# A change to a kernel

A Trainium2 kernel in raw Bass. Each change is traced through the code before it is run; then its result is given, and at the end why.

## The inputs

From the reference program:

~~~python
kernel_name = 'mk_adj_preln_d2_adj_r2_c40eba'
_drawn_inputs = setup_inputs
def setup_inputs(seed: int=0):
    np.random.seed(seed)
    _w = jnp.asarray
    def _rec_inputs():
        import jax
        import jax.numpy as jnp
        _gk = jax.random.key(seed)
        x = -0.0002037 + 1 * jax.random.normal(jax.random.fold_in(_gk, 1), (5000, 128), jnp.float32)
        _a = jax.random.bernoulli(jax.random.fold_in(_gk, 2), 0.0032, (5000, 5000))
        _af = _a.astype(jnp.float32)
        adj = _af
        return (x, adj)
    x, adj = _rec_inputs()
    def _L0_gnn_setup():
        import jax, jax.numpy as jnp
        import numpy as np
        N = 5000
        F = 128
        C = 16
        AL = 0.1
        EPS = 1e-12
        key = jax.random.key(seed)
        k1, k2, k3, k4 = jax.random.split(key, 4)
        A = (jax.random.uniform(k1, (N, N)) > 0.99).astype(jnp.float32)
        x = jax.random.normal(k2, (N, F), dtype=jnp.float32)
        h0 = jax.random.normal(k3, (N, F), dtype=jnp.float32)
        labels = jax.random.randint(k4, (N,), 0, C)
        y = jax.nn.one_hot(labels, C, dtype=jnp.float32)
        return {'input': x, 'A': A, 'h0': h0, 'y': y}
    _L0_gnn_all = _L0_gnn_setup()
    _L0_gnn_in = {k: v for k, v in _L0_gnn_all.items() if k in ('h0', 'y')}
    del _L0_gnn_all
    def _L1_gnn_setup():
        import jax, jax.numpy as jnp
        import numpy as np
        N = 4096
        D = 128
        ALPHA = 0.2
        NEG_INF = -9000000000000000.0
        key = jax.random.key(seed)
        k1, k2, k3, k4, k5, k6 = jax.random.split(key, 6)
        inputs = jax.random.normal(k1, (N, D), dtype=jnp.float32)
        adj = (jax.random.uniform(k2, (N, N)) < 32.0 / N).astype(jnp.float32)
        adj = jnp.maximum(adj, jnp.eye(N, dtype=jnp.float32))
        cmt_weight = jax.random.uniform(k3, (N, 1), dtype=jnp.float32)
        W = jax.random.normal(k4, (D, D), dtype=jnp.float32) * (1.0 / np.sqrt(D))
        a1 = jax.random.normal(k5, (D, 1), dtype=jnp.float32) * 0.1
        a2 = jax.random.normal(k6, (D, 1), dtype=jnp.float32) * 0.1
        return {'inputs': inputs, 'adj': adj, 'cmt_weight': cmt_weight, 'W': W, 'a1': a1, 'a2': a2}
    _L1_gnn_all = _L1_gnn_setup()
    _L1_gnn_in = {k: v for k, v in _L1_gnn_all.items() if k in ('cmt_weight', 'W', 'a1', 'a2')}
    del _L1_gnn_all
    return {'x': x, 'adj': adj, 'L0_gnn_h0': _L0_gnn_in['h0'], 'L0_gnn_y': _L0_gnn_in['y'], 'L1_gnn_cmt_weight': _L1_gnn_in['cmt_weight'], 'L1_gnn_W': _L1_gnn_in['W'], 'L1_gnn_a1': _L1_gnn_in['a1'], 'L1_gnn_a2': _L1_gnn_in['a2']}
def setup_inputs(seed=0):
    import zlib
    import numpy as np
    out = dict(_drawn_inputs(seed))
    spreads = {}
    factors = {'L1_gnn_a1': 3.676}
    for name, (base, spread) in spreads.items():
        noise = np.random.default_rng([zlib.crc32(name.encode()), seed]).standard_normal(out[name].shape)
        drawn = base * np.exp(spread * noise) if base else spread * noise
        out[name] = jnp.asarray(drawn.astype(out[name].dtype))
    for name, factor in factors.items():
        out[name] = (out[name] * factor).astype(out[name].dtype)
    return out
~~~

## The kernel

This version passes the check below. Parts that the changes do not touch are left out, as marked.

~~~python
from contextlib import ExitStack
import concourse.bass as bass
from concourse import mybir
ALU = mybir.AluOpType
ACT = mybir.ActivationFunctionType
F32 = mybir.dt.float32
F16 = mybir.dt.float16
BF16 = mybir.dt.bfloat16
U8 = mybir.dt.uint8
AX = mybir.AxisListType
RMAX = bass.bass_isa.ReduceOp.max
P = 128
N = 5000
F = 128
C = 16
GROUPS = 10
GR = N // GROUPS
T = 4
ST = (GR - P) // (T - 1)
DUP = P - ST
NT = GROUPS * T
GW = T * P
HALF = GROUPS // 2
SLOTS = 5
EPS = 1e-5
L1_EPS = 1e-12
H_SCALE = 1024.0
B_SCALE = 16384.0
SLOPE = 0.2
MIX = 0.9
PAIRS = NT // 2
FIRST = 2 * T
EARLY = NT - T
EARLY_PAIRS = 2
TAIL = (range(0, T - 1), range(T - 1, T))
NEG_ACT = (5,9,13)
F1 = F + 1
TW = 2 * F1 + 1
HT_STEPS, WH_STEPS = (26, 28), (30, 32)
def graph_layers(nc, x, adj, h0, y, w, a1, a2, out, spill, f1_dram):
    with ExitStack() as ctx:
        def sb(name, shape, dt=F32):
            return ctx.enter_context(nc.sbuf_tensor(name, shape, dt))
        def sem(name):
            return ctx.enter_context(nc.semaphore(name))
# ... lines 46 to 60 left out
        def at(lo, n, dt=F32):
            v = arena[:, lo:lo + n]
            return v if dt == F32 else v.bitcast(dt)
        hm = at(0, NT * TW, F16).rearrange("p (k c) -> p k c", k=NT)
        wh = at(0, NT * TW).rearrange("p (k c) -> p k c", k=NT)[:, :, F1:TW]
# ... lines 66 to 79 left out
        mpos = at(14968, 2048, BF16).rearrange("p (s j c) -> p s j c", s=4, j=2)
        mneg = at(17016, 2048, BF16).rearrange("p (s j c) -> p s j c", s=4, j=2)
        raw = [v.rearrange("p (t h c) -> p t h c", t=T, h=2)
               for v in (stage[:, :], at(19064, T * 2 * F1))]
        hsb = at(19064, P)
        f1t = [at(12408 + P * i, P) for i in range(2)]
        bcol, dcol, bwc, dwc, sc, ac, cc = (at(20096 + NT * i, NT) for i in range(7))
        mw = at(20416, P)
        pm, gm, sm, hs1 = at(20550, 2), at(20554, 2), at(20558, 8), at(20568, 1)
        f12 = at(20620, 2 * NT)
        f1c, f2c = f12[:, 0:NT], f12[:, NT:2 * NT]
        hsum, top, nf2 = at(20700, 3 * GROUPS), at(20730, 2 * GROUPS), at(20750, NT)
        sums_a = stage[:, 0:T * (F + F1)].rearrange("p (t c) -> p t c", t=T)
        num = raw[0][:, :, 0, :]
        zs = stage[:, :].rearrange("p (t m c) -> p t m c", t=T, m=2)
        ps = ctx.enter_context(nc.psum_tensor("ps", [P, 8, 512], F32))
        bT = [ps[:, b, :].bitcast(BF16)[:, 0:GW] for b in (0, 1)]
        bP = ps[:, 1, :]
        bY = [ps[:, b, :] for b in (2, 3)]
        acc_a = ps[:, 4:8, 0:F + F1]
        acc_b = ps[:, :, 0:2 * F1].rearrange("p (t m) c -> p t m c", m=2)
        x_in = [sem(f"x_in{g}") for g in range(GROUPS)]
        y_in, w_in = sem("y_in"), sem("w_in")
        const_set, ident_set, identb_set = sem("const_set"), sem("ident_set"), sem("identb_set")
        dve_step, pool_step = sem("dve_step"), sem("pool_step")
        yt_raw, yt_set = sem("yt_raw"), sem("yt_set")
        wT_raw, wT_set, wa_raw, wx_set = sem("wT_raw"), sem("wT_set"), sem("wa_raw"), sem("wx_set")
        stats_set, var_set, std_set = sem("stats_set"), sem("var_set"), sem("std_set")
        za_set, za_split, h_set = sem("za_set"), sem("za_split"), sem("h_set")
        h0_in, h0_added = sem("h0_in"), sem("h0_added")
        adj_in = [sem(f"adj_in{i}") for i in range(SLOTS)]
        blk_t, blk_y = sem("blk_t"), sem("blk_y")
        mask_set, g_set = sem("mask_set"), sem("g_set")
        group_done, staged_a, summed_a = sem("group_done"), sem("staged_a"), sem("summed_a")
        x1_set, spilled = sem("x1_set"), sem("spilled")
        var1_set, std1_set, zb_set = sem("var1_set"), sem("std1_set"), sem("zb_set")
        ht_raw, ht_set, wh_raw, wh_out = sem("ht_raw"), sem("ht_set"), sem("wh_raw"), sem("wh_out")
        hs_set, f1t_raw, f1t_set, f1_out, f1_in = (
            sem("hs_set"), sem("f1t_raw"), sem("f1t_set"), sem("f1_out"), sem("f1_in"))
        hsb_set, mean_raw, mw_set = sem("hsb_set"), sem("mean_raw"), sem("mw_set")
        pm_set, gm_set, sm_set, bd_set = sem("pm_set"), sem("gm_set"), sem("sm_set"), sem("bd_set")
        row_set, ac_set, bw_set = sem("row_set"), sem("ac_set"), sem("bw_set")
        zx_set, zx_hi, xm_set = sem("zx_set"), sem("zx_hi"), sem("xm_set")
        neg_step = sem("neg_step")
        reloaded, v_set = sem("reloaded"), sem("v_set")
        mp_set, mn_set, m_used = sem("mp_set"), sem("mn_set"), sem("m_used")
        tile_done, evac, fin = sem("tile_done"), sem("evac"), sem("fin")
        none_set, mean_in, rec_b = sem("none_set"), sem("mean_in"), sem("rec_b")
        relu_set, stage_free = sem("relu_set"), sem("stage_free")
        prep, top_set = sem("prep"), sem("top_set")
        out_ready, out_done = sem("out_ready"), sem("out_done")
        dve_turn, f12_set = sem("dve_turn"), sem("f12_set")
        def rows(src, row0, width, col0=0, ncols=None):
            v = src[bass.ds(row0, GR), :] if not isinstance(row0, int) else src[row0:row0 + GR, :]
            return bass.AP(tensor=v.tensor, offset=v.offset + col0,
                           ap=[[width, P], [ST * width, T], [1, ncols or width]])
        def of_turn(q):
            return (q + HALF) % GROUPS
        def dsn(i, n):
            return slice(i, i + n) if isinstance(i, int) else bass.ds(i, n)
        def one(v, i):
            return v[:, dsn(i, 1)].rearrange("p k c -> p (k c)")
        block = ctx.enter_context(nc.Block())
        @block.sync
        def _(sp):
            def load_f1(q):
                flat = f1_dram[of_turn(q) * T:(of_turn(q) + 1) * T, :]
                sp.dma_start(f1b[:, q % HALF * GW:(q % HALF + 1) * GW],
                             bass.AP(tensor=flat.tensor, offset=flat.offset, ap=[[0, P], [1, GW]])
                             ).then_inc(f1_in, 16)
            for g in range(GROUPS):
                sp.dma_start(xs[:, g * T:(g + 1) * T, :], rows(x, g * GR, F)).then_inc(x_in[g], 16)
            for g in range(GROUPS):
                if g:
                    sp.wait_ge(h0_added, g)
                else:
                    sp.wait_ge(h_set, GROUPS)
                sp.dma_start(h0buf, rows(h0, g * GR, F)).then_inc(h0_in, 16)
# ... lines 158 to 174 left out
            for q in range(GROUPS):
# ... lines 176 to 180 left out
                    sp.wait_ge(reloaded, (q + 1) * 16)
                if q == HALF - 1:
                    done = range(HALF)
                elif q >= HALF:
                    done = (q,)
                else:
                    done = ()
                for d in done:
                    sp.wait_ge(out_ready, d + (len(TAIL) if d == GROUPS - 1 else 1))
                    g = (d + HALF) % GROUPS
                    o = out[g * GR:(g + 1) * GR, :]
                    sp.dma_start(bass.AP(tensor=o.tensor, offset=o.offset,
                                         ap=[[F, ST], [ST * F, T], [1, F]]),
                                 xs[0:ST, g * T:(g + 1) * T, :]).then_inc(out_done, 16)
                    sp.dma_start(out[g * GR + T * ST:(g + 1) * GR, :], xs[ST:P, g * T + T - 1, :]
                                 ).then_inc(out_done, 16)
            sp.wait_ge(out_done, 16 * 2 * GROUPS)
        @block.gpsimd
        def _(pool):
            nc.gpsimd.memset(ident[:], 0.0).then_inc(pool_step, 1)
            nc.gpsimd.memset(identb[:], 0.0).then_inc(pool_step, 1)
            nc.gpsimd.memset(const[:, 0:1], EPS).then_inc(const_set, 1)
            nc.gpsimd.memset(const[:, 1:2], -2.0).then_inc(const_set, 1)
            pool.wait_ge(pool_step, 2)
            for i, done in ((ident, ident_set), (identb, identb_set)):
                nc.gpsimd.affine_select(out=i[:], in_=i[:], compare_op=ALU.not_equal, fill=1.0,
                                        base=0, pattern=[[-1, P]], channel_multiplier=1).then_inc(done, 1)
            nc.gpsimd.memset(const[:, 3:4], 1.0).then_inc(const_set, 1)
            pool.wait_ge(x_in[4], 16)
            def load(g, i):
                pool.dma_start(abuf[:, i % SLOTS], rows(adj, g * GR, N, i * GR, GR)
                               ).then_inc(adj_in[i % SLOTS], 16)
            def add_parts(p):
                pool.wait_ge(staged_a, p * 2 + 2)
                nc.gpsimd.tensor_tensor(sums_a[:, :, 0:F], sums_a[:, :, 0:F], sums_a[:, :, F1:F + F1],
                                        ALU.add).then_inc(summed_a, 1)
            def low_h(c):
                pool.wait_ge(za_split, 2 * c + 2)
                hg = hm[:, c * T:(c + 1) * T]
                nc.gpsimd.tensor_tensor(hg[:, :, F1:F + F1], za[:, c % 2], hg[:, :, 0:F], ALU.subtract
                                        ).then_inc(h_set, 1)
            for i in range(SLOTS):
                load(0, i)
            low_h(0)
            for i in range(GROUPS):
                if i + 1 < GROUPS:
                    low_h(i + 1)
                pool.wait_ge(blk_t, (i + 1) * T)
                load(0 if i + SLOTS < GROUPS else 1, (i + SLOTS) % GROUPS)
            add_parts(0)
            with pool.Fori(1, GROUPS - 1) as g:
                for i in range(GROUPS):
                    pool.wait_ge(blk_t, g * NT + (i + 1) * T)
                    load(g if i + SLOTS < GROUPS else g + 1, (i + SLOTS) % GROUPS)
                add_parts(g)
            for i in range(SLOTS):
                pool.wait_ge(blk_t, (GROUPS - 1) * NT + (i + 1) * T)
                load(GROUPS - 1, i + SLOTS)
            add_parts(GROUPS - 1)
            for i in range(2):
                pool.wait_ge(pm_set, i + 1)
                nc.gpsimd.partition_all_reduce(gm[:, i:i + 1], pm[:, i:i + 1], P, RMAX).then_inc(gm_set, 1)
            pool.wait_ge(bw_set, 1)
            for c in range(GROUPS):
                if c:
                    pool.wait_ge(xm_set, c)
                nc.gpsimd.tensor_tensor(
                    zs[:, :, 1, :], wh[:, c * T:(c + 1) * T, 0:F1],
# ... lines 249 to 251 left out
        def _(pe):
            pe.wait_ge(ident_set, 1)
            pe.wait_ge(y_in, 16 * T)
            for g in range(GROUPS):
                if g >= 2:
                    pe.wait_ge(yt_set, g - 1)
                for t in range(T):
                    last = nc.tensor.transpose(ps[0:C, g % 2, t * P:(t + 1) * P],
                                               ystage[:, g * T + t, :], ident[:])
                last.then_inc(yt_raw, 1)
            pe.wait_ge(w_in, 48)
            nc.tensor.transpose(ps[:, 4, 0:F], wraw, ident[:]).then_inc(wT_raw, 1)
            pe.wait_ge(wT_set, 1)
            nc.tensor.matmul(ps[:, 5, 0:2], wT, araw, start=True, stop=True).then_inc(wa_raw, 1)
            def fill(g, k, lead=False):
                i = k // T
                if k % T == 0:
                    pe.wait_ge(adj_in[i % SLOTS], g * (16 * GROUPS // SLOTS) + 16 * (i // SLOTS + 1))
                if not lead:
                    pe.wait_ge(mask_set, g * NT + (k - 1))
                for t in range(T):
                    c = ST * (k % T)
                    last = nc.tensor.transpose(bT[k % 2][:, t * P:(t + 1) * P],
                                               abuf[:, i % SLOTS, t, c:c + P], identb[:])
                last.then_inc(blk_t, 1)
            def labels(g, k):
                nc.tensor.matmul(bY[k % 2], yt[0:C, k * P:(k + 1) * P], yt[0:C, dsn(g * GW, GW)],
                                 start=True, stop=True).then_inc(blk_y, 1)
            def add(g, k, first):
                if first and k % T == 0:
                    pe.wait_ge(h_set, k // T + 1)
                pe.wait_ge(g_set, g * NT + (k + 1))
                for t in range(T):
                    if k == 0 and not first and t % 2 == 0:
                        pe.wait_ge(staged_a, g * 2 + (t // 2 - 1))
                    last = nc.tensor.matmul(acc_a[:, t, :], gbuf[:, k % 4, t * P:(t + 1) * P],
                                            hm[:, k, 0:F + F1], start=(k == 0), stop=(k == NT - 1))
                    if k == NT - 1 and t % 2:
                        last.then_inc(group_done, 1)
            def transpose_h(p, part, bank=bP):
                pe.wait_ge(zb_set, p + 1)
                for t in (2 * part, 2 * part + 1):
                    last = nc.tensor.transpose(bank[:, t * P:(t + 1) * P], zb[:, t, :], ident[:])
                last.then_inc(ht_raw, 1)
            def project(p, part, bank=bP):
                pe.wait_ge(ht_set, p * 2 + (part + 1))
                for i in range(2):
                    t = 2 * part + i
                    last = nc.tensor.matmul(bank[:, i * (F + 2):(i + 1) * (F + 2)], hT[:, t * P:(t + 1) * P],
                                            wx[:], start=True, stop=True)
                last.then_inc(wh_raw, 1)
            def group_a(g, first=False, final=False):
                for k in range(NT):
                    ahead = (g if k + 2 < NT else g + 1, (k + 2) % NT)
                    going = not (final and k + 2 >= NT)
                    if not first:
                        if k - 1 in HT_STEPS:
                            pe.wait_ge(ht_set, g * 2 + (HT_STEPS.index(k - 1) - 1))
                        if k - 1 in WH_STEPS:
                            pe.wait_ge(wh_out, g * 2 + (WH_STEPS.index(k - 1) - 1))
                    if going:
                        fill(*ahead)
                    if not first and k in (*HT_STEPS, *WH_STEPS):
                        pe.wait_ge(mask_set, g * NT + (k + 2))
                        if k in HT_STEPS:
                            transpose_h(g - 1, HT_STEPS.index(k))
                        else:
                            project(g - 1, WH_STEPS.index(k))
                    if k == 0 and not first:
                        pe.wait_ge(g_set, g * NT + (k + 1))
                        labels(*ahead)
                    add(g, k, first)
                    if going and (k or first):
                        labels(*ahead)
            pe.wait_ge(identb_set, 1)
            pe.wait_ge(yt_set, GROUPS)
            for k in range(2):
                fill(0, k, True)
                labels(0, k)
            group_a(0, first=True)
            with pe.Fori(1, GROUPS - 1) as g:
                group_a(g)
            group_a(GROUPS - 1, final=True)
            pe.wait_ge(f12_set, 1)
            nc.tensor.transpose(ps[0:EARLY, 2, 0:P], f12[:, 0:EARLY], ident[:]).then_inc(f1t_raw, 1)
            pe.wait_ge(mask_set, GROUPS * NT)
            transpose_h(GROUPS - 1, 0)
            transpose_h(GROUPS - 1, 1, ps[:, 0, :])
            pe.wait_ge(f1t_set, 1)
            for part in range(2):
                project(GROUPS - 1, part, bY[part])
            pe.wait_ge(f12_set, 2)
            nc.tensor.transpose(ps[0:NT - EARLY, 0, 0:P], f1c[:, EARLY:NT], ident[:]).then_inc(f1t_raw, 1)
            pe.wait_ge(f1t_set, 2)
            pe.wait_ge(staged_a, GROUPS * 2)
            def mean_wh():
                pe.wait_ge(hsb_set, 1)
                nc.tensor.matmul(ps[:, 2, 0:F], hsb, wx[:, 0:F], start=True, stop=True).then_inc(mean_raw, 1)
                pe.wait_ge(mw_set, 1)
            mean_wh()
            def turn(q, first=False):
                for p in range(PAIRS):
                    if first and p % 2 == 0:
                        pe.wait_ge(xm_set, p // 2 + 1)
                    pe.wait_ge(mp_set, q * PAIRS + (p + 1))
                    pe.wait_ge(mn_set, q * PAIRS + (p + 1))
                    for t in range(T):
                        if p == 0 and not first:
                            pe.wait_ge(evac, q * T + (t + 1 - T))
                        for j in range(2):
                            k = 2 * p + j
                            for m, src in enumerate((mpos, mneg)):
                                last = nc.tensor.matmul(
                                    acc_b[:, t, m, :], src[:, p % 4, j, t * P:(t + 1) * P],
                                    xm[:, k, m].rearrange("p h c -> p (h c)"),
                                    start=(k == 0), stop=(k == NT - 1))
                        if p == PAIRS - 1:
                            last.then_inc(tile_done, 1)
                    if p < PAIRS - 1:
                        last.then_inc(m_used, 1)
                    else:
                        pe.wait_ge(tile_done, q * T + T)
                        pe.sem_inc(m_used, 1)
            turn(0, first=True)
            with pe.Fori(1, GROUPS) as q:
                turn(q)
        @block.scalar
        def _(act):
            for t in range(T):
                act.dma_start(ystage.rearrange("p (g t) c -> p g t c", t=T)[:, :, t, :],
                              bass.AP(tensor=y.tensor, offset=y.offset + t * ST * C,
                                      ap=[[C, P], [GR * C, GROUPS], [1, C]])).then_inc(y_in, 16)
            act.dma_start(wraw, w).then_inc(w_in, 16)
            act.dma_start(araw[:, 0:1], a1).then_inc(w_in, 16)
            act.dma_start(araw[:, 1:2], a2).then_inc(w_in, 16)
            def deviation_0(i, lo, hi):
                act.wait_ge(var_set, i + 1)
                nc.scalar.activation(inv[:, lo:hi], mv[:, lo:hi, 1], ACT.Sqrt, bias=const[:, 0:1]
                                     ).then_inc(std_set, 1)
            act.wait_ge(const_set, 3)
            deviation_0(0, 0, FIRST)
            for g in range(GROUPS):
                act.wait_ge(yt_raw, g + 1)
                nc.scalar.copy(yt[0:C, g * GW:(g + 1) * GW], ps[0:C, g % 2, :]).then_inc(yt_set, 1)
            act.wait_ge(wT_raw, 1)
            nc.scalar.copy(wT, ps[:, 4, 0:F]).then_inc(wT_set, 1)
            act.wait_ge(wa_raw, 1)
            nc.scalar.copy(wx[:, F:F + 2], ps[:, 5, 0:2]).then_inc(wx_set, 1)
            nc.scalar.copy(wx[:, 0:F], wraw).then_inc(wx_set, 1)
            def high_h(c):
                act.wait_ge(za_set, c + 1)
                nc.scalar.activation(hm[:, c * T:(c + 1) * T, 0:F], za[:, c % 2], ACT.Relu, scale=H_SCALE
                                     ).then_inc(za_split, 1)
            def full_h(c):
                nc.scalar.activation(za[:, c % 2], za[:, c % 2], ACT.Relu, scale=H_SCALE
                                     ).then_inc(za_split, 1)
            def stage_a(p):
                for b in range(2):
                    act.wait_ge(group_done, p * 2 + (b + 1))
                    nc.scalar.copy(sums_a[:, 2 * b:2 * b + 2, :], acc_a[:, 2 * b:2 * b + 2, :]
                                   ).then_inc(staged_a, 1)
            def deviation(p):
                act.wait_ge(var1_set, p + 1)
                nc.scalar.activation(inv[:, dsn(p * T, T)], mv[:, dsn(p * T, T), 1], ACT.Sqrt,
                                     bias=const[:, 0:1]).then_inc(std1_set, 1)
            def relu_h(p, part, bank=bP):
                act.wait_ge(ht_raw, p * 2 + (part + 1))
                c = slice(2 * part * P, 2 * (part + 1) * P)
                nc.scalar.activation(hT[:, c], bank[:, c], ACT.Relu).then_inc(ht_set, 1)
            def collect(p, part, bank=bP):
                act.wait_ge(wh_raw, p * 2 + (part + 1))
                nc.scalar.copy(wh[:, dsn(p * T + 2 * part, 2), :],
                               bank[:, 0:2 * (F + 2)].rearrange("p (t c) -> p t c", t=2)
                               ).then_inc(wh_out, 1)
            def group_a(g, first=False, over=False):
                for k in range(NT):
                    if k == 0 and over:
                        act.wait_ge(spilled, g * 16 - 16 * (HALF - 1))
                    if not first and k - 2 in HT_STEPS:
                        relu_h(g - 1, HT_STEPS.index(k - 2))
                    act.wait_ge(blk_t, g * NT + (k + 1))
                    nc.scalar.activation(mask[:, dsn(g % HALF, 1), k, :].rearrange("p s c -> p (s c)"),
                                         bT[k % 2], ACT.Copy, scale=2.0).then_inc(mask_set, 1)
                    if first and k % T < 2 and k // T + 1 < GROUPS:
                        (high_h, full_h)[k % T](k // T + 1)
                    if not first:
                        if k == 1:
                            stage_a(g - 1)
                        if k == 15:
                            deviation(g - 1)
                        if k - 2 in WH_STEPS:
                            collect(g - 1, WH_STEPS.index(k - 2))
            high_h(0)
            full_h(0)
            deviation_0(1, FIRST, NT)
            group_a(0, first=True)
            with act.Fori(1, HALF) as g:
                group_a(g)
            with act.Fori(HALF, GROUPS) as g:
                group_a(g, over=True)
            stage_a(GROUPS - 1)
            act.wait_ge(f1t_raw, 1)
            nc.scalar.copy(f1t[0][0:EARLY, :], ps[0:EARLY, 2, 0:P]).then_inc(f1t_set, 1)
            deviation(GROUPS - 1)
            nc.scalar.activation(const[:, 2:3], const[:, 0:1], ACT.Exp)
            for part, bank in enumerate((bP, ps[:, 0, :])):
                relu_h(GROUPS - 1, part, bank)
            for part in range(2):
                collect(GROUPS - 1, part, bY[part])
            def hi_features(c):
                if c:
                    act.wait_ge(xm_set, c)
                for t in range(T):
                    k = c * T + t
                    last = nc.scalar.activation(zs[:, t, 0, :], wh[:, k, 0:F1], ACT.Copy,
                                                scale=bwc[:, k:k + 1])
                last.then_inc(zx_set, 1)
                act.wait_ge(zx_set, 2 * c + 2)
                nc.scalar.copy(xm[:, c * T:(c + 1) * T, :, 0, :], zs).then_inc(zx_hi, 1)
            def positive(q, p, first):
                act.wait_ge(v_set, q * PAIRS + (p + 1))
                if p >= 4 or not first:
                    act.wait_ge(m_used, q * PAIRS + (p - 3))
                if p in NEG_ACT and not first:
                    done = 2 * (NEG_ACT.index(p) - len(NEG_ACT))
                    per = 2 * len(NEG_ACT)
                    nc.scalar.activation(mneg[:, p % 4], vbuf[:, p % 4], ACT.Abs, bias=const[:, 1:2]
# ... lines 479 to 485 left out
            def evacuate(q):
                act.wait_ge(stage_free, q + 1)
                g4 = of_turn(q) * T
                for t in range(T):
                    act.wait_ge(tile_done, q * T + (t + 1))
                    for m, factor in enumerate((ac, cc)):
                        last = nc.scalar.activation(raw[m][:, t].rearrange("p h c -> p (h c)"),
                                                    acc_b[:, t, m, :], ACT.Copy,
                                                    scale=factor[:, dsn(g4 + t, 1)])
                    last.then_inc(evac, 1)
            def edgeless(q, part=0, tiles=range(T)):
                act.wait_ge(none_set, q + 1 + part)
                for t in tiles:
                    last = nc.scalar.activation(raw[1][:, t, 0, 0:F], mw, ACT.Copy,
                                                scale=den[:, 0, t:t + 1])
                last.then_inc(mean_in, 1)
            def divide(q, part=0, tiles=range(T)):
                act.wait_ge(rec_b, q + 1 + part)
                for t in tiles:
                    last = nc.scalar.activation(num[:, t, 0:F], num[:, t, 0:F], ACT.Relu, scale=rec[:, t:t + 1])
                last.then_inc(relu_set, 1)
            def turn(q, first=False):
                for p in range(PAIRS):
                    if p >= EARLY_PAIRS or not first:
                        positive(q, p, first)
                    if not first:
                        if p == 1:
                            act.wait_ge(ac_set, 2)
# ... lines 514 to 517 left out
                        if p == 14:
                            divide(q - 1)
                    if first and p % 2 == 0 and p // 2 + 1 < GROUPS:
                        hi_features(p // 2 + 1)
                    if first and p == 1:
                        act.wait_ge(row_set, 2)
                        nc.scalar.activation(ac, ac, ACT.Exp).then_inc(ac_set, 1)
# ... lines 525 to 529 left out
            act.wait_ge(f1t_raw, 2)
            nc.scalar.copy(f1t[1][0:NT - EARLY, :], ps[0:NT - EARLY, 0, 0:P]).then_inc(f1t_set, 1)
            for p in range(1, EARLY_PAIRS):
                positive(0, p, True)
# ... lines 534 to 543 left out
        def _(dve):
            step = [0]
            def chain(ins):
                step[0] += 1
                ins.then_inc(dve_step, 1)
                dve.wait_ge(dve_step, step[0])
            chain(nc.vector.memset(hm[:, :, F:F1], 1.0))
            nc.vector.memset(hm[0:DUP].rearrange("p (g t) c -> p g t c", t=T)[:, :, 1:T, F], 0.0)
            def statistics(g):
                if g < GROUPS:
                    dve.wait_ge(x_in[g], 16)
                    for k in range(g * T, g * T + T):
                        last = nc.vector.bn_stats(stats[:, k, :], xs[:, k, :])
                    last.then_inc(stats_set, 1)
            def aggregate(g):
                dve.wait_ge(stats_set, g + 1)
                for k in range(g * T, g * T + T):
                    last = nc.vector.bn_aggr(mv[:, k, :], stats[:, k, :])
                if g in (FIRST // T - 1, GROUPS - 1):
                    last.then_inc(var_set, 1)
            def newton(lo, n):
                i, t, v = inv[:, lo:lo + n], tmp[:, 0:n], mv[:, lo:lo + n, 1]
                chain(nc.vector.reciprocal(t, i))
                chain(nc.vector.scalar_tensor_tensor(t, v, EPS, t, ALU.add, ALU.mult))
                chain(nc.vector.tensor_tensor(t, t, i, ALU.add))
                chain(nc.vector.tensor_scalar(t, t, 0.5, None, ALU.mult))
                chain(nc.vector.reciprocal(i, t))
                chain(nc.vector.memset(i[0:DUP].rearrange("p (g t) -> p g t", t=T)[:, :, 1:T], 0.0))
            def normalise(dst, g, tiles=range(T)):
                for t in tiles:
                    k = g * T + t
                    last = nc.vector.tensor_scalar(dst[:, t, :], one(xs, k), mv[:, dsn(k, 1), 0],
                                                   inv[:, dsn(k, 1)], ALU.subtract, ALU.mult)
                return last
            def rows_0(c, tiles=range(T)):
                if c >= 2 and 0 in tiles:
                    dve.wait_ge(h_set, c - 1)
                last = normalise(za[:, c % 2], c, tiles)
                if T - 1 in tiles:
                    last.then_inc(za_set, 1)
            def recip(p):
                dve.wait_ge(staged_a, p * 2 + 2)
                nc.vector.tensor_scalar(rec[:], sums_a[:, :, F], L1_EPS, H_SCALE / MIX, ALU.max, ALU.mult
                                        ).then_inc(prep, 1)
            def recip2(p):
                dve.wait_ge(prep, p * PREP + 1)
                nc.vector.reciprocal(rec[:], rec[:]).then_inc(prep, 1)
            def add_h0(p, half):
                dve.wait_ge(h0_in, p * 16 + 16)
                xg = xs[:, dsn(p * T + 2 * half, 2), :].rearrange("p t c -> p (t c)")
                last = nc.vector.scalar_tensor_tensor(
                    xg, h0buf[:, 2 * half:2 * half + 2].rearrange("p t c -> p (t c)"), 1.0 - MIX, xg,
                    ALU.mult, ALU.add)
                if half:
                    last.then_inc(h0_added, 1)
            def update(p, t):
                if t == 0:
                    dve.wait_ge(h0_added, p + 1)
                    dve.wait_ge(prep, p * PREP + 2)
                    dve.wait_ge(summed_a, p + 1)
                xk = one(xs, p * T + t)
                nc.vector.scalar_tensor_tensor(xk, sums_a[:, t, 0:F], rec[:, t:t + 1], xk,
                                               ALU.mult, ALU.add).then_inc(x1_set, 1)
            def moments(p, t):
                dve.wait_ge(x1_set, p * T + (t + 1))
                dve.sem_inc(dve_turn, 1)
                nc.vector.bn_stats(stats1[:, t, :], one(xs, p * T + t)).then_inc(prep, 1)
            def gather(p):
                dve.wait_ge(prep, p * PREP + 6)
                dve.sem_inc(dve_turn, 1)
                for t in range(T):
                    last = nc.vector.bn_aggr(mv1[:, t, :], stats1[:, t, :])
                last.then_inc(prep, 1)
            def keep(p):
                dve.wait_ge(prep, p * PREP + 7)
                nc.vector.tensor_copy(mv[:, dsn(p * T, T), :], mv1[:, :, :]).then_inc(var1_set, 1)
            def newton_step(p, i):
                if i == 0:
                    dve.wait_ge(std1_set, p + 1)
                else:
                    dve.wait_ge(prep, p * PREP + (7 + i))
                dve.sem_inc(dve_turn, 1)
                for n, make in enumerate(NEWTON):
                    if n == i:
                        make(inv[:, dsn(p * T, T)], tmp[:, 0:T], mv[:, dsn(p * T, T), 1]).then_inc(prep, 1)
            NEWTON = (
                lambda i, t, v: nc.vector.reciprocal(t, i),
                lambda i, t, v: nc.vector.scalar_tensor_tensor(t, v, EPS, t, ALU.add, ALU.mult),
                lambda i, t, v: nc.vector.tensor_tensor(t, t, i, ALU.add),
                lambda i, t, v: nc.vector.tensor_scalar(t, t, 0.5, None, ALU.mult),
                lambda i, t, v: nc.vector.reciprocal(i, t),
            )
            PREP = 12
            def rows_h(p, t):
                if t == 0:
                    dve.wait_ge(prep, p * PREP + PREP)
                last = normalise(zb, p, (t,))
                if t == T - 1:
                    last.then_inc(zb_set, 1)
            def sum_h(p, part):
                dve.wait_ge(ht_set, p * 2 + (part + 1))
                hv = hT.rearrange("p (t c) -> p t c", t=T)
                last = nc.vector.tensor_reduce(hsum[:, dsn(p * 3 + part, 1)],
                                               hv[:, 2 * part:2 * part + 2, DUP:P], AX.XY, ALU.add)
                if part:
                    last = nc.vector.tensor_reduce(hsum[:, dsn(p * 3 + 2, 1)], hv[:, 0, 0:DUP], AX.X,
                                                   ALU.add)
                last.then_inc(hs_set, 1)
            def largest(p, part):
                dve.wait_ge(wh_out, p * 2 + (part + 1))
                nc.vector.tensor_reduce(top[:, dsn(p * 2 + part, 1)], wh[:, dsn(p * T + 2 * part, 2), 0:F],
                                        AX.XY, ALU.max, apply_absolute_value=True).then_inc(top_set, 1)
            PARTS = {
                0: lambda p: add_h0(p, 0), 1: lambda p: add_h0(p, 1), 3: lambda p: recip(p), 4: lambda p: recip2(p),
                5: lambda p: update(p, 0), 6: lambda p: update(p, 1),
                7: lambda p: update(p, 2), 8: lambda p: update(p, 3),
                9: lambda p: moments(p, 0), 10: lambda p: moments(p, 1),
                11: lambda p: moments(p, 2), 12: lambda p: moments(p, 3),
                13: lambda p: gather(p), 14: lambda p: keep(p),
                17: lambda p: newton_step(p, 0), 18: lambda p: newton_step(p, 1),
                19: lambda p: newton_step(p, 2), 20: lambda p: newton_step(p, 3),
                21: lambda p: newton_step(p, 4), 22: lambda p: rows_h(p, 0), 23: lambda p: rows_h(p, 1),
                24: lambda p: rows_h(p, 2), 25: lambda p: rows_h(p, 3),
                HT_STEPS[0] + 3: lambda p: sum_h(p, 0), HT_STEPS[1] + 3: lambda p: sum_h(p, 1),
                WH_STEPS[0] + 3: lambda p: largest(p, 0), WH_STEPS[1] + 3: lambda p: largest(p, 1),
            }
            def group_a(g, first=False):
                for k in range(NT):
                    dve.wait_ge(mask_set, g * NT + (k + 1))
                    dve.wait_ge(blk_y, g * NT + (k + 1))
                    m = mask[:, dsn(g % HALF, 1), k, :].rearrange("p s c -> p (s c)")
                    nc.vector.scalar_tensor_tensor(gbuf[:, k % 4, :], m, 0.5, bY[k % 2],
                                                   ALU.mult, ALU.mult).then_inc(g_set, 1)
                    if first and k // T + 2 < GROUPS:
                        rows_0(k // T + 2, (k % T,))
                    if not first and k in PARTS:
                        PARTS[k](g - 1)
            for g in range(FIRST // T + 1):
                statistics(g)
                if g:
                    aggregate(g - 1)
            for g in range(FIRST // T + 1, FIRST // T + 3):
                statistics(g)
                aggregate(g - 1)
            dve.wait_ge(std_set, 1)
            newton(0, FIRST)
            rows_0(0)
# ... lines 691 to 699 left out
            def compare(q, p, first):
                if p >= 4 or not first:
                    dve.wait_ge(mp_set, q * PAIRS + (p - 3))
                    dve.wait_ge(mn_set, q * PAIRS + (p - 3))
                for j in range(2):
                    k = 2 * p + j
                    m = mask[:, dsn(q % HALF, 1), k, :].rearrange("p s c -> p (s c)")
                    last = nc.vector.scalar_tensor_tensor(
                        vbuf[:, p % 4, j, :], f1b[:, dsn(q % HALF * GW, GW)], nf2[:, k:k + 1], m,
                        ALU.is_gt, ALU.add)
                last.then_inc(v_set, 1)
            def negative(q, p, first):
                dve.wait_ge(v_set, q * PAIRS + (p + 1))
                if p in NEG_ACT and not first:
                    dve.wait_ge(mn_set, q * PAIRS + p)
                    dve.sem_inc(mn_set, 1)
                    return
                if p >= 4 or not first:
                    dve.wait_ge(m_used, q * PAIRS + (p - 3))
                nc.vector.tensor_scalar(mneg[:, p % 4], vbuf[:, p % 4], 2.0, None, ALU.is_equal
                                        ).then_inc(mn_set, 1)
            def columns(lo, hi):
                nc.vector.tensor_copy(f12.rearrange("p (c k) -> p c k", c=2)[:, :, lo:hi],
                                      wh[:, lo:hi, F:F + 2].rearrange("p k c -> p c k")
                                      ).then_inc(f12_set, 1)
                chain(nc.vector.tensor_scalar(nf2[:, lo:hi], wh[:, lo:hi, F + 1], -1.0, None, ALU.mult))
# ... lines 726 to 764 left out
            def low_features(c):
                dve.wait_ge(zx_hi, c + 1)
                xg = xm[:, c * T:(c + 1) * T]
                nc.vector.tensor_tensor(xg[:, :, :, 1, :], zs, xg[:, :, :, 0, :], ALU.subtract
                                        ).then_inc(xm_set, 1)
            FIN = 5
            def add_sums(q):
                dve.wait_ge(evac, q * T + T)
                nc.vector.tensor_tensor(raw[0], raw[0], raw[1], ALU.add).then_inc(fin, 1)
            def add_low(q):
                dve.wait_ge(fin, q * FIN + 1)
                nc.vector.tensor_tensor(num, num, raw[0][:, :, 1, :], ALU.add).then_inc(fin, 1)
            def edgeless(q):
                dve.wait_ge(fin, q * FIN + 2)
                nc.vector.tensor_scalar(den[:, 0, :], num[:, :, F], 0.0, None, ALU.is_equal
                                        ).then_inc(none_set, 1)
            def whole(q):
                dve.wait_ge(none_set, q + 1)
                nc.vector.tensor_tensor(den[:, 1, :], num[:, :, F], den[:, 0, :], ALU.add
                                        ).then_inc(fin, 1)
            def invert(q):
                dve.wait_ge(fin, q * FIN + 3)
                nc.vector.reciprocal(den[:, 1, :], den[:, 1, :]).then_inc(fin, 1)
            def scale_rec(q):
                dve.wait_ge(fin, q * FIN + 4)
                nc.vector.tensor_scalar(rec[:], den[:, 1, :], sm[:, 2:3], None, ALU.mult).then_inc(fin, 1)
            def add_mean(q):
                dve.wait_ge(mean_in, q + 1)
                dve.wait_ge(fin, q * FIN + 5)
                nc.vector.tensor_tensor(num[:, :, 0:F], num[:, :, 0:F], raw[1][:, :, 0, 0:F], ALU.add
                                        ).then_inc(rec_b, 1)
            def result(q):
                dve.wait_ge(relu_set, q + 1)
                xg = xs[:, dsn(of_turn(q) * T, T), :]
                nc.vector.tensor_tensor(xg, xg, num[:, :, 0:F], ALU.add).then_inc(out_ready, 1)
            def free_stage(q):
                dve.wait_ge(out_ready, q + 1)
                dve.sem_inc(stage_free, 1)
            RESULT = {
                5: lambda q: add_sums(q), 6: lambda q: add_low(q), 7: lambda q: edgeless(q),
                8: lambda q: whole(q), 9: lambda q: invert(q), 10: lambda q: scale_rec(q),
                14: lambda q: add_mean(q), 18: lambda q: result(q), 19: lambda q: free_stage(q),
            }
            def turn(q, first=False, back=False):
                for p in range(PAIRS + 1):
                    if p == 0 and back:
                        dve.wait_ge(reloaded, q * 16 - 16 * (HALF - 1))
                    if p == 0 and not first:
                        dve.wait_ge(f1_in, q * 16 + 16)
                    early = first and p < EARLY_PAIRS
                    if p < PAIRS and not early:
                        compare(q, p, first)
                    if first and p % 2 == 0 and p < PAIRS:
                        low_features(p // 2)
                    if not first and p in RESULT:
                        RESULT[p](q - 1)
                    if p > 0 and not (first and p - 1 < EARLY_PAIRS):
                        negative(q, p - 1, first)
            turn(0, first=True)
# ... lines 824 to 849 left out
_INS = ["x", "adj", "L0_gnn_h0", "L0_gnn_y", "L1_gnn_W", "L1_gnn_a1", "L1_gnn_a2"]
def kernel(**inputs):
# ... lines 852 to 856 left out
    for name in _INS:
        a = _np.ascontiguousarray(inputs[name])
        arrays[f"in_{name}_dram"] = a
        args.append(nc.dram_tensor(f"in_{name}_dram", a.shape, mybir.dt.from_np(a.dtype),
                                   kind="ExternalInput").ap())
    out = nc.dram_tensor("out_0_dram", (N, F), F32, kind="ExternalOutput").ap()
    spill = nc.dram_tensor("mask_spill", (HALF, P, NT * GW), U8, kind="Internal").ap()
    f1_dram = nc.dram_tensor("f1_row", (NT, P), F32, kind="Internal").ap()
# ... lines 865 to 868 left out
~~~

## The check

Each version is built for the chip and then run in the instruction-level simulator with its race detector on. The run must end, and the outputs must be finite and agree with the reference within bounds. A version can fail by a data race, a semaphore race, a deadlock, NaN or inf, wrong values, a read of memory that it has not written, or a refusal by the build. The simulator fills memory that was never written with NaN and refuses most reads of bytes that still belong to an earlier tile.

## Change 1, to the kernel above

~~~diff
--- before.py
+++ after.py
@@ -110,7 +110,8 @@
         adj_in = [sem(f"adj_in{i}") for i in range(SLOTS)]
         blk_t, blk_y = sem("blk_t"), sem("blk_y")
         mask_set, g_set = sem("mask_set"), sem("g_set")
-        group_done, staged_a, summed_a = sem("group_done"), sem("staged_a"), sem("summed_a")
+        group_done, summed_a = sem("group_done"), sem("summed_a")
+        staged_a, staged_v = sem("staged_a"), sem("staged_v")
         x1_set, spilled = sem("x1_set"), sem("spilled")
         var1_set, std1_set, zb_set = sem("var1_set"), sem("std1_set"), sem("zb_set")
         ht_raw, ht_set, wh_raw, wh_out = sem("ht_raw"), sem("ht_set"), sem("wh_raw"), sem("wh_out")
@@ -211,7 +212,8 @@
                 pool.dma_start(abuf[:, i % SLOTS], rows(adj, g * GR, N, i * GR, GR)
                                ).then_inc(adj_in[i % SLOTS], 16)
             def add_parts(p):
-                pool.wait_ge(staged_a, p * 2 + 2)
+                pool.wait_ge(staged_a, p + 1)
+                pool.wait_ge(staged_v, p + 1)
                 nc.gpsimd.tensor_tensor(sums_a[:, :, 0:F], sums_a[:, :, 0:F], sums_a[:, :, F1:F + F1],
                                         ALU.add).then_inc(summed_a, 1)
             def low_h(c):
@@ -283,7 +285,7 @@
                 pe.wait_ge(g_set, g * NT + (k + 1))
                 for t in range(T):
                     if k == 0 and not first and t % 2 == 0:
-                        pe.wait_ge(staged_a, g * 2 + (t // 2 - 1))
+                        pe.wait_ge(staged_v if t else staged_a, g)
                     last = nc.tensor.matmul(acc_a[:, t, :], gbuf[:, k % 4, t * P:(t + 1) * P],
                                             hm[:, k, 0:F + F1], start=(k == 0), stop=(k == NT - 1))
                     if k == NT - 1 and t % 2:
@@ -406,10 +408,8 @@
                 nc.scalar.activation(za[:, c % 2], za[:, c % 2], ACT.Relu, scale=H_SCALE
                                      ).then_inc(za_split, 1)
             def stage_a(p):
-                for b in range(2):
-                    act.wait_ge(group_done, p * 2 + (b + 1))
-                    nc.scalar.copy(sums_a[:, 2 * b:2 * b + 2, :], acc_a[:, 2 * b:2 * b + 2, :]
-                                   ).then_inc(staged_a, 1)
+                act.wait_ge(group_done, p * 2 + 1)
+                nc.scalar.copy(sums_a[:, 0:2, :], acc_a[:, 0:2, :]).then_inc(staged_a, 1)
             def deviation(p):
                 act.wait_ge(var1_set, p + 1)
                 nc.scalar.activation(inv[:, dsn(p * T, T)], mv[:, dsn(p * T, T), 1], ACT.Sqrt,
@@ -429,6 +429,8 @@
                         act.wait_ge(spilled, g * 16 - 16 * (HALF - 1))
                     if not first and k - 2 in HT_STEPS:
                         relu_h(g - 1, HT_STEPS.index(k - 2))
+                    if not first and k - 2 in WH_STEPS:
+                        collect(g - 1, WH_STEPS.index(k - 2))
                     act.wait_ge(blk_t, g * NT + (k + 1))
                     nc.scalar.activation(mask[:, dsn(g % HALF, 1), k, :].rearrange("p s c -> p (s c)"),
                                          bT[k % 2], ACT.Copy, scale=2.0).then_inc(mask_set, 1)
@@ -439,8 +441,6 @@
                             stage_a(g - 1)
                         if k == 15:
                             deviation(g - 1)
-                        if k - 2 in WH_STEPS:
-                            collect(g - 1, WH_STEPS.index(k - 2))
             high_h(0)
             full_h(0)
             deviation_0(1, FIRST, NT)
@@ -581,8 +581,12 @@
                 last = normalise(za[:, c % 2], c, tiles)
                 if T - 1 in tiles:
                     last.then_inc(za_set, 1)
+            def stage_v(p):
+                dve.wait_ge(group_done, p * 2 + 2)
+                nc.vector.tensor_copy(sums_a[:, 2:4, :], acc_a[:, 2:4, :]).then_inc(staged_v, 1)
             def recip(p):
-                dve.wait_ge(staged_a, p * 2 + 2)
+                dve.wait_ge(staged_a, p + 1)
+                dve.wait_ge(staged_v, p + 1)
                 nc.vector.tensor_scalar(rec[:], sums_a[:, :, F], L1_EPS, H_SCALE / MIX, ALU.max, ALU.mult
                                         ).then_inc(prep, 1)
             def recip2(p):
@@ -654,7 +658,7 @@
                 nc.vector.tensor_reduce(top[:, dsn(p * 2 + part, 1)], wh[:, dsn(p * T + 2 * part, 2), 0:F],
                                         AX.XY, ALU.max, apply_absolute_value=True).then_inc(top_set, 1)
             PARTS = {
-                0: lambda p: add_h0(p, 0), 1: lambda p: add_h0(p, 1), 3: lambda p: recip(p), 4: lambda p: recip2(p),
+                0: lambda p: stage_v(p), 1: lambda p: add_h0(p, 0), 2: lambda p: add_h0(p, 1), 3: lambda p: recip(p), 4: lambda p: recip2(p),
                 5: lambda p: update(p, 0), 6: lambda p: update(p, 1),
                 7: lambda p: update(p, 2), 8: lambda p: update(p, 3),
                 9: lambda p: moments(p, 0), 10: lambda p: moments(p, 1),
~~~

### Trace

1. The diff, in order.
- Semaphores: `staged_a` stays and `staged_v` is new.
- Pool `add_parts(p)`: `staged_a >= p*2+2` becomes `staged_a >= p+1` and `staged_v >= p+1`.
- PE `add`, at k == 0 outside the first group: t=0 waits `staged_a >= g`, t=2 waits `staged_v >= g` (acc_a banks 4,5 and 6,7).
- ACT `stage_a(p)`: one copy of `acc_a[:, 0:2]` into `sums_a[:, 0:2]`, one increment of `staged_a`, after `group_done >= 2p+1`.
- ACT `group_a`: `collect` moves ahead of the `blk_t` wait of its step.
- DVE `stage_v(p)`: new copy of `acc_a[:, 2:4]` after `group_done >= 2p+2`, increments `staged_v`. `recip` waits on both semaphores.
- `PARTS`: step 0 is `stage_v`, and the two `add_h0` halves move to steps 1 and 2.

2. The new name. `staged_v = sem("staged_v")` adds one hardware semaphore. The Trainium skill's overview gives 256 per NeuronCore, and the printed lists name roughly a hundred, so room is not in doubt.

3. Is the DVE copy legal? `acc_a[:, 2:4, :]` is banks 6 and 7, 257 fp32 columns each, and `sums_a` is `[P, T, 257]` in SBUF fp32. Shapes match at [128, 2, 257]. The skill's PSUM page lets VectorE read PSUM, and there is only one tensor input. Legal.

4. Can ACT and DVE collide in PSUM, or with PE? ACT reads banks 4 and 5; DVE reads 6 and 7. PE increments `group_done` at t=1 and t=3 of k=39. For group p those are values 2p+1 and 2p+2, and PE matmuls complete in program order, so value 2p+1 means banks 4 and 5 are final and 2p+2 means all four are. In the next group PE writes t=0 after `staged_a >= g`. `stage_a(g-1)` makes the value g, which gives 1 for g=1, 5 for g=5, 9 for g=9. t=2 and t=3 follow `staged_v >= g`, made by `stage_v(g-1)`. The banks are ordered both ways.

5. Do the new waits form a cycle inside a group? At k=0 of group g, DVE writes gbuf and increments `g_set`, then enters `stage_v(g-1)`, which waits for `group_done >= 2g`, met by group g-1's k=39. PE at k=0 does `fill(g,2)` (needs `mask_set >= g*NT+1`), then waits `g_set >= g*NT+1`, incremented before `stage_v`. ACT reaches `stage_a` at k=1, needing `blk_t >= g*NT+2`, which PE made at k=39 of the previous group. No engine waits on itself here.

6. Does `stage_v(p)` overwrite `sums_a[:, 2:4]` while old readers are active? Readers of group p-1 are `add_parts(p-1)`, `recip(p-1)` and `update(p-1, t)`. `update` waits `summed_a >= p`, so the Pool work has finished. `moments` waits `x1_set >= (p-1)*T + t+1` on DVE for each update, steps before `stage_v(p)`. Closed by `x1_set`. The new readers, `recip` and `add_parts`, wait on both halves.

7. The later `add_h0`. Step 1 handles half 0, step 2 handles half 1 and increments `h0_added`; `update(p, 0)` at step 5 waits `h0_added >= p+1`. Step 2 was empty in the old table, so no entry is displaced.

8. Does the earlier `collect` stall ACT for ever? At ACT step 32 it waits `wh_raw >= 2(g-1)+1`. PE issues that `project` at k=30, after `mask_set >= g*NT+32`, meaning masks 0 to 31. ACT has issued those before step 32. Its `ht_set` comes from `relu_h` at ACT step 28. At step 34 the second `project` at PE k=32 needs masks 0 to 33, again already issued. PE's `fill` of block 33 at k=31 waits for `wh_out >= 2g-1`, which this collect provides; block 35 at k=33 waits for 2g. Bank 1 stays guarded and the order is free of a cycle.

9. Which other lines wait on `staged_a`? After the last group PE has an untouched line: `pe.wait_ge(staged_a, GROUPS * 2)`, that is 20. Count the increments. `stage_a(g - 1)` runs at k == 1 for g=1 to 9: loop `Fori(1, HALF)` gives 4 and `Fori(HALF, GROUPS)` gives 5. Then `stage_a(GROUPS - 1)` gives one more. At one increment per call the total is 10. The old body gave two per call, 20 exactly, which is how that wait was met.

10. Could something else raise it? The new DVE increments go to `staged_v`, not to `staged_a`. No other printed line increments `staged_a`. Some ACT and DVE tail lines are left out, but the diff does not touch them, and with the printed old total already 20 nothing points to ten further increments there. The tail of DVE that would call `stage_v(9)` is also left out; whether it does is undecided, but `staged_a` stops at 10 regardless.

11. What follows on PE? The blocked wait sits before `mean_wh()` and before `turn(0, first=True)`. PE never issues the `mean_raw` matmul nor any `acc_b` matmul, so `tile_done` and `m_used` stay at 0. ACT's `evacuate` waits for `tile_done >= 1` and never passes; `positive` at p=4 waits for `m_used >= 1`. `out_ready` never reaches its counts, and SP ends on `out_done >= 320`. Nothing else can release PE.

12. Weighing. The new PSUM accesses, the `sums_a` reuse and the moved `collect` all close on waits. One consumer was left at the old scale: PE wants 20 of a semaphore whose printed increments end at 10. It is met on every schedule, after the ten groups of the first layer, and no earlier race or bad value appeared in the printed lines. The forecast is a hang.

Verdict before the run: it deadlocks (chance of passing: 3 in 100).

### Result

The version deadlocked.

~~~text
DeadlockException: Deadlock detected!
simulate(): machine quiescent with 34 timeline(s) still parked — deadlock:
  core 0 I-113: parked on SemWait { wait: SyncWait { sync_type: semaphore, id: 173, ant_name: Some("v_set"), wait_mode: sem_ge_imm, wait_value: Some(20), wait_reg: None }, receive_overhead_ns: 0 }
  core 0 I-1983: parked on SemWait { wait: SyncWait { sync_type: semaphore, id: 142, ant_name: Some("staged_a"), wait_mode: sem_ge_imm, wait_value: Some(20), wait_reg: None }, receive_overhead_ns: 12 }
  core 0 I-351: parked on SemWait { wait: SyncWait { sync_type: semaphore, id: 170, ant_name: Some("xm_set"), wait_mode: sem_ge_imm, wait_value: Some(1), wait_reg: None }, receive_overhead_ns: 35 }
  core 0 I-3577: parked on SemWait { wait: SyncWait { sync_type: semaphore, id: 170, ant_name: Some("xm_set"), wait_mode: sem_ge_imm, wait_value: Some(1), wait_reg: None }, receive_overhead_ns: 8 }
[cut]
~~~

## Trying a fix

Step 9 found it: I-1983 is PE at `pe.wait_ge(staged_a, GROUPS * 2)`, wait_value 20 against 10 increments. `turn` rewrites banks 4 to 7 through `acc_b`, so PE needs ten increments from each copier. Other printed `staged_a` waits are already rescaled. The message is cut.

~~~diff
--- before.py
+++ after.py
@@ -346,5 +346,6 @@
             nc.tensor.transpose(ps[0:NT - EARLY, 0, 0:P], f1c[:, EARLY:NT], ident[:]).then_inc(f1t_raw, 1)
             pe.wait_ge(f1t_set, 2)
-            pe.wait_ge(staged_a, GROUPS * 2)
+            pe.wait_ge(staged_a, GROUPS)
+            pe.wait_ge(staged_v, GROUPS)
             def mean_wh():
                 pe.wait_ge(hsb_set, 1)
~~~

`staged_a` reaches 10 after `stage_a(GROUPS - 1)`. For `staged_v`, the two waits on `xm_set` at 1 besides PE's are Pool's and ACT's; Pool gets there only after `add_parts(GROUPS - 1)`, hence `staged_v` had reached 10. Both waits therefore pass, and every copy of `acc_a` precedes the `acc_b` writes. The remaining risk is a race or wrong value in the second layer, which the hang hid; the change barely touches it. Chance of passing: 92 in 100.

The patched version passed the check.

The pass confirms that ten increments reach each semaphore, the tail's `staged_v` included, and that no second-layer fault was hidden; the patched version was not run on a chip. The patch cures the fault. It gives up no part of the change: both waits only restore the order the old wait on both halves gave. The forecast's argument about Pool took the printed `xm_set` waits as all there are; the pass bears out only its conclusion, that `staged_v` reaches 10.

## Why change 1 failed

The rule, from the code: a `wait_ge` for N is met only if the increments that can still come bring the semaphore to at least N. Before the change one count covered both halves of every copy, two increments a call, so one wait guarded all four banks.

A chip would hang too (not run): the skill's hang guide names unsatisfiable semaphore waits as a kernel-level cause.

The trace in hindsight. The trace's verdict of a deadlock was right. Steps 9 and 10 decided it, and they hold.

Step 10 left open whether the hidden DVE tail calls `stage_v(9)`. The patched version waits for `staged_v` at 10 and passes, so the tenth increment exists. Step 11 derived the downstream stall from `tile_done` and `m_used`; the printed part of the message shows waits on `v_set` and `xm_set` instead. ACT's printed wait for `xm_set` at 1 is in `hi_features(1)`, at p=0 of its first turn, so ACT never reaches the `m_used` wait at p=4 or `evacuate`, as step 11 had it. DVE makes `xm_set`, and likely stopped first because its left-out lines need `mean_raw`.

To carry over. When a change alters how often a semaphore is incremented or splits it in two, find every wait on it, those in the tail after the loops included, and recompute each threshold against the new total.
